# A change to a kernel

A Trainium2 kernel in raw Bass. Each change is traced through the code before it is run; then its result is given, and at the end why.

## The inputs

From the reference program:

~~~python
kernel_name = 'mk_vit_tower_d1_tok_img1024_r4_765c38'
~~~

The reference program's inputs, by name, type and shape:

~~~text
x: float32 [16, 3, 96, 96]
L0_tok_W: float32 [256, 768]
L0_tok_b: float32 [256]
L0_tok_class_token: float32 [1, 1, 256]
L0_tok_pos_embedding: float32 [1, 37, 256]
L0_attn_Wq: float32 [256, 1024]
L0_attn_bq: float32 [1024]
L0_attn_Wk: float32 [256, 1024]
L0_attn_bk: float32 [1024]
L0_attn_Wv: float32 [256, 1024]
L0_attn_bv: float32 [1024]
L0_attn_Wo: float32 [1024, 256]
L0_attn_bo: float32 [256]
L0_ffn_router_w: float32 [256, 8]
L0_ffn_router_b: float32 [8]
L0_ffn_w1: float32 [8, 256, 1024]
L0_ffn_b1: float32 [8, 1024]
L0_ffn_w2: float32 [8, 1024, 256]
L0_ffn_b2: float32 [8, 256]
~~~

## The kernel

This version passes the check below. Parts that the changes do not touch are left out, as marked.

~~~python
from contextlib import ExitStack
import concourse.bass as bass
from concourse import mybir
IMAGES, CHANNELS, SIDE, PATCH = 16, 3, 96, 16
GRID = SIDE // PATCH
SEQ = GRID * GRID + 1
TOKENS = IMAGES * SEQ
D = 256
DC = D // 128
PATCH_IN = CHANNELS * PATCH * PATCH
PC = PATCH_IN // 128
HEADS, HD = 16, 64
PAIRS = HEADS * HD // 128
EXPERTS, HIDDEN = 8, 1024
HC = HIDDEN // 128
CAP = -(-TOKENS * 5 // (EXPERTS * 4))
SLOTS = EXPERTS * CAP
HALF_SLOTS = SLOTS // 2
EMB_ROWS = SEQ + 2
LOW_ROWS = 64
ALL_ROWS = 112
TILES = [(s, min(128, TOKENS - s)) for s in range(0, TOKENS, 128)]
NT = len(TILES)
PER = 3
AT = [(s, min(PER * SEQ, TOKENS - s)) for s in range(0, TOKENS, PER * SEQ)]
W3 = PER * SEQ
HALF = TOKENS // 2
EPS = 1e-5
BIG = 2.0 ** 126
WARM_UP = 10
SPLIT = 2
RB_ROWS = 65
C_ID, C_EPS, C_TRI, C_ONE, C_SLOT, C_EXP, C_ML, C_MR, C_TOK, C_SPARE, C_END = 0, 128, 136, 264, 392, 488, 496, 608, 720, 730, 736
ROWS = 96
PARTS = 2 * EXPERTS + 2
def build(nc, patches, wT, emb, consts, wq, wk, wv, bqk, bv, wo, bo, rw, rb, w1, b1, w2, b2, out):
    f32, f32r, bf16, u32 = mybir.dt.float32, mybir.dt.float32r, mybir.dt.bfloat16, mybir.dt.uint32
    ALU, ACT, AX = mybir.AluOpType, mybir.ActivationFunctionType, mybir.AxisListType
    ctx = ExitStack()
    with ctx:
        def sem(name):
            return ctx.enter_context(nc.semaphore(name))
        arena = ctx.enter_context(nc.sbuf_tensor("arena", [128, 212736 // 4], f32))
        base = nc.sbuf_base - 212736
        at = [base]
        def region(n_bytes):
            start = at[0]
            at[0] += -(-n_bytes // 32) * 32
            assert at[0] <= base + 212736
            return start
        def sb(name, shape, dt, offset=None):
            n_bytes = 2 if dt == bf16 else 4
            for n in shape[1:]:
                n_bytes *= n
            return nc.alloc_sbuf_tensor_at(name, shape, dt, offset=region(n_bytes) if offset is None else offset)
        EXPERT_BYTES = 4 * (DC * HIDDEN + HC * D)
# ... lines 57 to 95 left out
        w1_sb = [sb(f"w1_{e}", [128, DC, HIDDEN], f32, slot_at[e]) for e in range(EXPERTS)]
# ... lines 97 to 121 left out
        b1_sb = sb("b1_sb", [128, EXPERTS, HC], f32)
# ... lines 123 to 132 left out
        first = sb("first", [128, NT, EXPERTS], f32)
# ... lines 134 to 152 left out
        bank = [ctx.enter_context(nc.psum_tensor(f"bank{i}", [128, 512], f32)) for i in range(8)]
# ... lines 154 to 160 left out
        def sems(names):
            return [sem(n) for n in names.split()]
# ... lines 163 to 173 left out
        V_ORDER = [(0, 0), (1, 0), (0, 1), (1, 1)] + [(t, half) for t in range(2, NT) for half in range(2)]
        (patch_mm, ln_T, v_mm, qk_mm, scores_mm, e_T, pv_mm, wo_mm, router_mm, count_mm, dispatch_mm, gate_mm,
         gate_T, up_mm, down_mm) = sems(
            "patch_mm ln_T v_mm qk_mm scores_mm e_T pv_mm wo_mm router_mm count_mm dispatch_mm gate_mm "
            "gate_T up_mm down_mm")
        warm_mm = sem("warm_mm")
        rb_zero, rb_high_ready, rb_low_ready, rb_ready = sems("rb_zero rb_high_ready rb_low_ready rb_ready")
        (h_ready, std_ready, lnT_hi_ready, lnT_ready, qk0_ready, exp_ready, oT_ready, gate_exp_ready,
         xe0_ready, gate_rows_ready, gelu_table, gelu_ready) = sems(
            "h_ready std_ready lnT_hi_ready lnT_ready qk0_ready exp_ready oT_ready gate_exp_ready "
            "xe0_ready gate_rows_ready gelu_table gelu_ready")
        (zeros_ready, wo_hi_ready, oT_lo_ready, bf_ready, stats_ready, mv_ready, rstd_ready, ln_ready, lnT_lo_ready, w_hi_ready, v_ready, qk1_ready,
         max_ready, inv_ready, eT_ready, h2_ready, top_ready, top_at_ready, first_ready, chosen_ready, logits_ready,
         slot_ready, p_ready, shifted_ready, gate_sum_ready, gate_inv_ready, gates_ready, gate_hi_ready,
         gate_lo_ready, xe1_ready, slot_gate_hi_ready, slot_gate_ready, hidden_hi_ready, hidden_ready) = sems(
            "zeros_ready wo_hi_ready oT_lo_ready bf_ready stats_ready mv_ready rstd_ready ln_ready lnT_lo_ready w_hi_ready v_ready qk1_ready "
            "max_ready inv_ready eT_ready h2_ready top_ready top_at_ready first_ready chosen_ready logits_ready "
            "slot_ready p_ready shifted_ready gate_sum_ready gate_inv_ready gates_ready gate_hi_ready "
            "gate_lo_ready xe1_ready slot_gate_hi_ready slot_gate_ready hidden_hi_ready hidden_ready")
        (token_no_ready, token_low_ready, token_ready, spare_ready, row_found_ready, row_at_ready, y_gated, y_blank, row_blank_ready, b2_gated) = sems(
            "token_no_ready token_low_ready token_ready spare_ready row_found_ready row_at_ready y_gated y_blank row_blank_ready b2_gated")
        zero_ready, w_lo_ready, hb_ready, norm_ready, x_hi_ready, x_lo_ready, upto_ready, w2_hi_ready, w2_lo0_ready, w2_lo1_ready, wo_lo_ready = sems(
            "zero_ready w_lo_ready hb_ready norm_ready x_hi_ready x_lo_ready upto_ready w2_hi_ready w2_lo0_ready w2_lo1_ready wo_lo_ready")
        V_BANKS, QK_BANKS, LATE_QK_BANK = [0, 1, 2], [3, 4, 7], 7
        EMBED_BANKS = range(NT)
        E_BANKS = [4, 5]
        WO_BANKS = [7, 7, 0, 7, 3]
        LNT2_BANKS = [1, 5, 1, 5, 5]
        ROUTER_BANKS = [4, 2, 4, 3, 4]
        LOGIT_COLS, COUNT_COLS = slice(0, EXPERTS), slice(EXPERTS, 2 * EXPERTS)
        XE_BANKS = [[0, 1], [2, 7]]
        GATE_BANKS = [3, 2]
        UP_BANKS, HIDDEN_BANKS, DOWN_BANKS = [4, 7], [0, 1], [5, 6]
        def lnT_bank(i):
            return bank[5 + i % 2 if i < NT else LNT2_BANKS[i - NT]]
        def out_bank(g):
            return bank[7 if g == 6 else 6]
        def score_bank(g, b):
            return bank[2 * (g % 2) + b]
        GROUPS = [(0, len(AT) - 1)] + [(0, a) for a in range(len(AT) - 1)] + [(1, a) for a in range(len(AT))]
        NG = len(GROUPS)
        QK_UNITS = [(pair, which, half) for pair in range(PAIRS // 2) for which in range(2) for half in range(2)]
        QK_UNITS += [(pair, which, half) for half in range(2) for pair in range(PAIRS // 2, PAIRS) for which in range(2)]
        EARLY = len(QK_UNITS) // 2 + 1
        LATE_PLACES = [(0, 1), (0, 2), (0, 1), (0, 1), (0, 1), (0, 1), (0, 1), (0,)]
        FIRST_LATE = len(QK_UNITS) * 3 // 4 - EARLY
        LATE_AT = {}
        for s, places in enumerate(LATE_PLACES):
            for k in places:
                LATE_AT[s, k] = EARLY + len(LATE_AT)
        assert EARLY + len(LATE_AT) == len(QK_UNITS)
        WO_STEP = NG - 2
        LOW_LAST = (WO_STEP - 3,)
        SPLIT_STEPS = (WO_STEP - 2, WO_STEP - 1)
        W_PIECES = [(2, c, half) for half in range(2) for c in range(DC)]
        W_PIECES += [(i, c, half) for half in range(2) for i in range(2) for c in range(DC)]
        V_MOVES = []
        for t, (ts, tn) in enumerate(TILES):
            for a, (s, n) in enumerate(AT):
                lo, hi = max(s, ts), min(s + n, ts + tn)
                whole = lo + max(0, hi - lo) // 16 * 16
                V_MOVES += [(t, a, x, y) for x, y in ((lo, whole), (whole, hi)) if x < y]
        V_PIECES = 4
        WO_PIECES = 4
        def late_bank(k):
            return bank[6 if k in (1, 3) else LATE_QK_BANK]
        def late_unit(step, k):
            return LATE_AT.get((step, k))
        block = ctx.enter_context(nc.Block())
        @block.sync
        def _(sp):
            for i in range(2):
                cs = slice(i * PC // 2, (i + 1) * PC // 2)
                for t in range(SPLIT):
                    sp.dma_start(patches_sb[:, t, cs, :], patches[:, t, cs, :]).then_inc(half_in[t][i], 16)
            for t in range(SPLIT, NT):
                sp.dma_start(patches_sb[:, t, :, :], patches[:, t, :, :]).then_inc(patches_in[t], 16)
                if t == SPLIT:
                    sp.dma_start(const_sb[:, 0:C_TRI], consts[:, 0:C_TRI]).then_inc(ident_in, 16)
            sp.dma_start(const_sb[:, C_TRI:C_END], consts[:, C_TRI:C_END]).then_inc(const_in, 16)
            for i, w in ((2, wv), (0, wq), (1, wk)):
                sp.dma_start(w_raw[:, i, :, :], w.rearrange("(c p) n -> p c n", p=128)).then_inc(w_in[i], 16)
                if i == 2:
                    sp.dma_start(bv_sb[:, :], bv.unsqueeze(0).to_broadcast([128, 1024])).then_inc(bv_in, 16)
            sp.dma_start(wo_sb[:, :, :], wo.rearrange("(c p) n -> p c n", p=128)).then_inc(wo_in, 16)
            sp.dma_start(bqk_sb[:, :, :], bqk).then_inc(bqk_in, 16)
            sp.dma_start(bo_sb[:, :], bo.unsqueeze(0).to_broadcast([128, D])).then_inc(bo_in, 16)
            sp.dma_start(rw_sb[:, :, :], rw.rearrange("(c p) n -> p c n", p=128)).then_inc(router_in, 16)
            sp.dma_start(rb_sb[:, :], rb.unsqueeze(0).to_broadcast([128, EXPERTS])).then_inc(router_in, 16)
            sp.dma_start(b1_sb[:, :, :], b1).then_inc(b1_in, 16)
            def load_expert(e):
                sp.dma_start(w1_sb[e][:, :, :], w1[e].rearrange("(c p) n -> p c n", p=128)).then_inc(expert_in[e], 16)
                sp.dma_start(w2_sb[e][:, :, :], w2[e].rearrange("(c p) n -> p c n", p=128)).then_inc(expert_in[e], 16)
            for t, a, first_row, end_row in V_MOVES:
                sp.wait_ge(v_ready, V_ORDER.index((t, 1)) + 1)
                sp.dma_start(v_sb[first_row - AT[a][0]:end_row - AT[a][0], a, :],
                             v_rows[first_row - TILES[t][0]:end_row - TILES[t][0], t, :]).then_inc(v_grouped, 16)
            sp.wait_ge(v_grouped, 16 * len(V_MOVES))
            load_expert(0)
            sp.wait_ge(v_mm, 2 * NT)
            sp.wait_ge(qk_mm, len(QK_UNITS))
            load_expert(1)
            sp.dma_start(b2_sb[:, :, :], b2.unsqueeze(0).to_broadcast([CAP, EXPERTS, D])).then_inc(b2_in, 16)
            sp.wait_ge(pv_mm, NG)
            load_expert(2)
            sp.wait_ge(wo_mm, NT)
            load_expert(3)
            load_expert(4)
            def set_out(t):
                s, n = TILES[t]
                sp.wait_ge(h2_ready, t + 1)
                sp.dma_start(out[s:s + n, :], h_sb[0:n, t, :]).then_inc(out_set, 16)
            for t in range(NT):
                set_out(t)
            for e, used in ((5, 0), (6, 1), (7, 2)):
                sp.wait_ge(down_mm, used + 1)
                load_expert(e)
            sp.wait_ge(out_set, 16 * NT)
            sp.wait_ge(y_added, 16 * EXPERTS)
        @block.gpsimd
        def _(pool):
            pool.memset(logits[:, :, :], 0.0).then_inc(zero_ready, 1)
            pool.memset(top8[:, :, :], 0.0).then_inc(zero_ready, 1)
            pool.memset(first[:, :, :], 0.0).then_inc(zero_ready, 1)
            pool.memset(slot[:, :, :], 0.0).then_inc(zero_ready, 1)
            pool.memset(chosen[:, :, :], 0.0).then_inc(zero_ready, 1)
# ... lines 300 to 327 left out
            def low_x(t):
                n = TILES[t][1]
                pool.wait_ge(x_hi_ready, t + 1)
                pool.tensor_tensor(x_lo[0:n, t, :], ln_sb[0:n, (NT + t) % 3, :], x_hi[0:n, t, :].bitcast(f32),
                                   ALU.subtract).then_inc(x_lo_ready, 1)
            def sum_chosen(t):
                n = TILES[t][1]
                pool.wait_ge(chosen_ready, t + 1)
                if t == 0:
                    pool.tensor_copy(chosen_upto[:, 0, :], chosen[:, 0, :]).then_inc(upto_ready, 1)
                else:
                    pool.wait_ge(upto_ready, t)
                    pool.tensor_tensor(chosen_upto[:, t, :], chosen_upto[:, t - 1, :], chosen[:, t, :],
                                       ALU.add).then_inc(upto_ready, 1)
# ... lines 342 to 350 left out
            def low_w2(e):
                cs = slice(HC // 2, HC)
                pool.wait_ge(w2_hi_ready, 2 * e + 2)
                pool.tensor_tensor(w2_lo[e][:, cs, :], w2_sb[e][:, cs, :], w2_hi[e % 2][:, cs, :].bitcast(f32),
                                   ALU.subtract).then_inc(w2_lo1_ready, 1)
            def add_y(e):
                pool.wait_ge(y_gated, e + 1)
                if e == 0:
                    pool.wait_ge(row_at_ready, 1)
                    pool.wait_ge(out_set, 16 * NT)
                else:
                    pool.wait_ge(y_added, 16 * e)
                pool.indirect_dma_start(out[:, :], bass.IndirectOffsetOnAxis(ap=row_at[:, e:e + 1], axis=0),
                                        y_sb[:, e % 2, :], None, compute_op=ALU.add).then_inc(y_added, 16)
# ... lines 365 to 373 left out
        def _(act):
            for i in range(2):
                cs = slice(i * PC // 2, (i + 1) * PC // 2)
                act.dma_start(wT_sb[:, cs, :], wT[:, cs, :]).then_inc(wT_in[i], 16)
            act.dma_start(emb_sb[:, :], emb).then_inc(emb_in, 16)
            act.wait_ge(zeros_ready, 1)
            act.activation(warm[:, :], zeros_bf[0:1, 0:1], ACT.Sqrt).then_inc(sqrt_table, 1)
            def std_of(i):
                n = TILES[i % NT][1]
                act.wait_ge(mv_ready, i + 1)
                act.activation(std[0:n, i:i + 1], mean_var[0:n, i, 1:2], ACT.Sqrt, bias=eps[0:n, :]).then_inc(std_ready, 1)
            def copy_lnT(i):
                s, n = TILES[i % NT]
                act.wait_ge(ln_T, i + 1)
                src = lnT_bank(i)[:, 0:D].rearrange("p (c n) -> p c n", c=DC)[:, :, 0:n]
                if i < NT:
                    act.activation(lnT_hi[:, :, s:s + n], src, ACT.Copy).then_inc(lnT_hi_ready, 1)
                else:
                    act.activation(lnT_sb[:, :, s:s + n], src, ACT.Copy).then_inc(lnT_ready, 1)
            def weight_high(k):
                i, c, half = W_PIECES[k]
                cols = slice(half * 512, (half + 1) * 512)
                act.wait_ge(w_in[i], 16)
                act.activation(w_hi[:, i, c, cols], w_raw[:, i, c, cols], ACT.Copy).then_inc(w_hi_ready, 1)
# ... lines 398 to 400 left out
            def copy_h(t):
                n = TILES[t][1]
                act.wait_ge(ln_ready, t + 1)
                act.activation(h_sb[0:n, t, :], bank[EMBED_BANKS[t]][0:n, 0:D], ACT.Copy).then_inc(h_ready, 1)
            def high_patches(t):
                act.wait_ge(patches_in[t], 16)
                act.activation(split_hi[:, t - SPLIT, :, :], patches_sb[:, t, :, :], ACT.Copy).then_inc(split_hi_ready, 1)
# ... lines 408 to 443 left out
            for u in range(EARLY):
                pair, which, half = QK_UNITS[u]
                act.wait_ge(qk_mm, u + 1)
                act.activation((qT_sb, kT_sb)[which][:, pair, half * HALF:(half + 1) * HALF],
                               bank[QK_BANKS[u % 3]][:, 0:HALF], ACT.Identity,
                               bias=bqk_sb[:, which, pair:pair + 1]).then_inc(qk0_ready, 1)
            def exps(g, b):
                n = AT[GROUPS[g][1]][1]
                if g >= 2 and b == 0:
                    act.wait_ge(e_T, 2 * (g - 1))
                act.wait_ge(max_ready, 2 * g + b + 1)
                for j in range(4):
                    act.activation(e_sb[0:n, g % 2, b, j, 0:n], score_bank(g, b)[0:n, j * W3:j * W3 + n], ACT.Exp,
                                   bias=neg_max[0:n, g % 2, b, j:j + 1],
                                   accum_out=row_sum[0:n, g % 2, b, j:j + 1]).then_inc(exp_ready, 1)
            def copy_oT(g):
                o, a = GROUPS[g]
                s, n = AT[a]
                act.wait_ge(pv_mm, g + 1)
                act.activation(oT_hi[:, 4 * o:4 * o + 4, s:s + n],
                               out_bank(g)[:, 0:4 * W3].rearrange("p (j n) -> p j n", j=4)[:, :, 0:n],
                               ACT.Copy).then_inc(oT_ready, 1)
# ... lines 466 to 472 left out
            def high_x(t):
                n = TILES[t][1]
                act.wait_ge(ln_ready, NT + t + 1)
                act.activation(x_hi[0:n, t, :], ln_sb[0:n, (NT + t) % 3, :], ACT.Copy).then_inc(x_hi_ready, 1)
            def copy_logits(t):
                n = TILES[t][1]
                act.wait_ge(top_at_ready, t + 1)
                act.activation(logits[0:n, t, :], bank[ROUTER_BANKS[t]][0:n, LOGIT_COLS], ACT.Copy).then_inc(logits_ready, 1)
# ... lines 481 to 499 left out
            def high_w2(e, halves=(0, 1)):
                act.wait_ge(expert_in[e], 32)
                if e == 0:
                    act.wait_ge(wo_mm, NT)
                elif e == 1:
                    act.wait_ge(dispatch_mm, 2 * NT)
                    act.wait_ge(x_lo_ready, NT)
                else:
                    act.wait_ge(down_mm, e - 1)
                for k in halves:
                    cs = slice(k * HC // 2, (k + 1) * HC // 2)
                    act.activation(w2_hi[e % 2][:, cs, :], w2_sb[e][:, cs, :], ACT.Copy).then_inc(w2_hi_ready, 1)
            std_of(NT + 4)
            high_w2(0, (0,))
# ... lines 514 to 518 left out
            act.wait_ge(shifted_ready, 1)
            act.activation(gate_exp[:, :, :], shifted[:, :, :], ACT.Exp).then_inc(gate_exp_ready, 1)
            act.wait_ge(b1_in, 16)
            act.activation(warm[:, :], b1_sb[0:1, 0, 0:1], ACT.Gelu).then_inc(gelu_table, 1)
            for half in range(2):
                act.wait_ge(dispatch_mm, 2 * NT - 1 + half)
                act.activation(xe_sb[:, 0, 4 * half:4 * half + 4, :],
                               bank[XE_BANKS[0][half]][:, 0:HALF_SLOTS].rearrange("p (e c) -> p e c", e=4),
                               ACT.Copy).then_inc(xe0_ready, 1)
                if half == 0:
                    high_w2(0, (1,))
            def gate_b2(e):
                if e == 0:
                    act.wait_ge(b2_in, 16)
                    act.wait_ge(slot_gate_ready, 1)
                act.activation(b2_sb[:, e, :], b2_sb[:, e, :], ACT.Copy, scale=slot_gate[:, e:e + 1])\
                   .then_inc(b2_gated, 1)
            for e in range(EXPERTS):
                for q in range(2):
                    act.wait_ge(up_mm, 2 * e + q + 1)
                    if e >= 1:
                        act.wait_ge(hidden_ready, 2 * (e - 1) + q + 1)
                    else:
                        act.wait_ge(xe0_ready, q + 1)
                    for k in range(4):
                        c = 4 * q + k
                        act.activation(bank[HIDDEN_BANKS[q]][:, k * CAP:(k + 1) * CAP],
                                       bank[UP_BANKS[q]][:, k * CAP:(k + 1) * CAP], ACT.Gelu, bias=b1_sb[:, e, c:c + 1]).then_inc(gelu_ready, 1)
                if e == 1:
                    for half in range(2):
                        act.wait_ge(gate_mm, half + 1)
                        act.activation(gate_rows[:, 4 * half:4 * half + 4, :],
                                       bank[GATE_BANKS[half]][0:PARTS, 0:HALF_SLOTS].rearrange("p (e c) -> p e c", e=4),
                                       ACT.Copy).then_inc(gate_rows_ready, 1)
                if e >= 2:
                    gate_b2(e - 1)
                if e + 1 < EXPERTS:
                    high_w2(e + 1)
                if e == 1:
                    gate_b2(0)
            gate_b2(EXPERTS - 1)
        @block.vector
        def _(dve):
            def moments(i):
                t = i % NT
                n = TILES[t][1]
                src = bank[EMBED_BANKS[t]][0:n, 0:D] if i < NT else h_sb[0:n, t, :]
                dve.bn_stats(stats[0:n, i, :], src).then_inc(stats_ready, 1)
                dve.wait_ge(stats_ready, i + 1)
                dve.bn_aggr(mean_var[0:n, i, :], stats[0:n, i, :]).then_inc(mv_ready, 1)
            def normalise(i):
                t = i % NT
                n = TILES[t][1]
                dve.wait_ge(std_ready, i + 1)
                dve.reciprocal(rstd[0:n, i:i + 1], std[0:n, i:i + 1]).then_inc(rstd_ready, 1)
                dve.wait_ge(rstd_ready, i + 1)
                if i >= 3:
                    dve.wait_ge(ln_T, i - 2)
                if i >= NT + 3:
# ... lines 578 to 581 left out
            def lnT_low(t):
                s, n = TILES[t]
                dve.wait_ge(lnT_hi_ready, t + 1)
                dve.tensor_tensor(lnT_lo[:, :, s:s + n],
                                  lnT_bank(t)[:, 0:D].rearrange("p (c n) -> p c n", c=DC)[:, :, 0:n],
                                  lnT_hi[:, :, s:s + n].bitcast(f32), ALU.subtract).then_inc(lnT_lo_ready, 1)
            dve.memset(zeros_bf[:, :], 0.0).then_inc(zeros_ready, 1)
            for i in range(2):
                cs = slice(i * PC // 2, (i + 1) * PC // 2)
                dve.wait_ge(wT_in[i], 16)
                dve.tensor_copy(wT_hi[:, cs, :], wT_sb[:, cs, :]).then_inc(wT_hi_ready, 1)
                dve.wait_ge(wT_hi_ready, i + 1)
                dve.tensor_tensor(wT_lo[:, cs, :], wT_sb[:, cs, :], wT_hi[:, cs, :].bitcast(f32), ALU.subtract)\
# ... lines 595 to 620 left out
            for k in range(WO_PIECES):
                cs = slice(k * PAIRS // WO_PIECES, (k + 1) * PAIRS // WO_PIECES)
                dve.tensor_copy(wo_hi[:, cs, :], wo_sb[:, cs, :]).then_inc(wo_hi_ready, 1)
            def row_max(g, b):
                n = AT[GROUPS[g][1]][1]
                dve.wait_ge(scores_mm, 2 * g + b + 1)
                if g >= 2:
                    dve.wait_ge(exp_ready, 8 * (g - 2) + 4 * (b + 1))
                dve.tensor_reduce(neg_max[0:n, g % 2, b, :],
                                  score_bank(g, b)[0:n, 0:4 * W3].rearrange("p (j n) -> p j n", j=4)[:, :, 0:n],
                                  AX.X, ALU.max, negate=True).then_inc(max_ready, 1)
            def copy_eT(g, halves=(0, 1)):
                n = AT[GROUPS[g][1]][1]
                if g >= 2:
                    dve.wait_ge(pv_mm, g - 1)
                for b in halves:
                    dve.wait_ge(e_T, 2 * g + b + 1)
                    dve.tensor_copy(eT_sb[0:n, g % 2, b, :, 0:n],
                                    bank[E_BANKS[b]][0:n, 0:4 * W3].rearrange("p (j n) -> p j n", j=4)[:, :, 0:n])\
                       .then_inc(eT_ready, 1)
            def inverse_sums(g, b):
                n = AT[GROUPS[g][1]][1]
                dve.wait_ge(exp_ready, 8 * g + 4 * (b + 1))
                if g >= 2:
                    dve.wait_ge(norm_ready, 2 * (g - 2) + b + 1)
                dve.reciprocal(row_inv[0:n, g % 2, b, :], row_sum[0:n, g % 2, b, :]).then_inc(inv_ready, 1)
            def low_oT(g):
                o, a = GROUPS[g]
                s, n = AT[a]
                dve.wait_ge(oT_ready, g + 1)
                dve.tensor_tensor(oT_lo[:, 4 * o:4 * o + 4, s:s + n],
                                  out_bank(g)[:, 0:4 * W3].rearrange("p (j n) -> p j n", j=4)[:, :, 0:n],
                                  oT_hi[:, 4 * o:4 * o + 4, s:s + n].bitcast(f32), ALU.subtract).then_inc(oT_lo_ready, 1)
            def late_qk(u):
                if u is not None:
                    pair, which, half = QK_UNITS[u]
                    dve.wait_ge(qk_mm, u + 1)
                    dve.tensor_scalar((qT_sb, kT_sb)[which][:, pair, half * HALF:(half + 1) * HALF],
                                      late_bank(u - EARLY)[:, 0:HALF], bqk_sb[:, which, pair:pair + 1], None,
                                      ALU.add).then_inc(qk1_ready, 1)
# ... lines 661 to 675 left out
            def residual(t):
                s, n = TILES[t]
                dve.wait_ge(wo_mm, t + 1)
                dve.wait_ge(hb_ready, t + 1)
                dve.tensor_tensor(h_sb[0:n, t, :], h_sb[0:n, t, :], bank[WO_BANKS[t]][0:n, 0:D], ALU.add)\
                   .then_inc(h2_ready, 1)
                dve.wait_ge(h2_ready, t + 1)
                moments(NT + t)
            def early_max(step):
                return len(AT) < step <= WO_STEP
# ... lines 686 to 742 left out
            def choose(t):
# ... lines 744 to 753 left out
                dve.scalar_tensor_tensor(chosen[0:n, t, :], expert_no[0:n, :], top_at[0:n, t, 1:2],
                                         first[0:n, t, :], ALU.is_equal, ALU.add).then_inc(chosen_ready, 1)
            def place(t):
                n = TILES[t][1]
                dve.wait_ge(count_mm, t + 1)
                dve.wait_ge(chosen_ready, t + 1)
                dve.tensor_tensor(slot[0:n, t, :], bank[ROUTER_BANKS[t]][0:n, COUNT_COLS], chosen[0:n, t, :],
                                  ALU.mult).then_inc(slot_ready, 1)
                dve.wait_ge(slot_ready, t + 1)
                step = EXPERTS if t < NT - 1 else EXPERTS // 2
                for e in range(0, EXPERTS, step):
                    dve.tensor_tensor(p_sb[0:n, t, e:e + step, :], slot_no[0:n, :].unsqueeze(1).to_broadcast([n, step, CAP]),
                                      slot[0:n, t, e:e + step].unsqueeze(2).to_broadcast([n, step, CAP]),
                                      ALU.is_equal).then_inc(p_ready, 1)
# ... lines 768 to 805 left out
            def slot_gates():
                dve.wait_ge(gate_T, 1)
                picked = bank[GATE_BANKS[0]][0:CAP, 0:EXPERTS * PARTS]
                dve.tensor_copy(slot_gate_hi[:, :], picked[:, 0::PARTS + 1]).then_inc(slot_gate_hi_ready, 1)
                dve.tensor_copy(token_low[:, :], picked[:, 2 * EXPERTS::PARTS]).then_inc(token_low_ready, 1)
                dve.wait_ge(slot_gate_hi_ready, 1)
                dve.tensor_tensor(slot_gate[:, :], slot_gate_hi[:, :], picked[:, EXPERTS::PARTS + 1], ALU.add)\
                   .then_inc(slot_gate_ready, 1)
                dve.wait_ge(token_low_ready, 1)
                dve.tensor_tensor(token[:, :], token_low[:, :], picked[:, 2 * EXPERTS + 1::PARTS], ALU.add)\
                   .then_inc(token_ready, 1)
                dve.wait_ge(token_ready, 1)
                dve.tensor_scalar(spare_row[:, :], token[:, :], 0.0, spare[0:CAP, :], ALU.is_equal, ALU.mult)\
                   .then_inc(spare_ready, 1)
                dve.wait_ge(spare_ready, 1)
                dve.scalar_tensor_tensor(row_found[:, :], token[:, :], -1.0, spare_row[:, :], ALU.add, ALU.add)\
                   .then_inc(row_found_ready, 1)
                dve.wait_ge(row_found_ready, 1)
                dve.wait_ge(row_blank_ready, 1)
                dve.tensor_copy(row_at[0:CAP, :], row_found[:, :]).then_inc(row_at_ready, 1)
            def split_hidden(e):
                for q in range(2):
                    cs = slice(q * HC // 2, (q + 1) * HC // 2)
                    dve.wait_ge(gelu_ready, 8 * e + 4 * (q + 1))
                    if e >= 2:
                        dve.wait_ge(down_mm, e - 1)
                    hidden = bank[HIDDEN_BANKS[q]][:, 0:4 * CAP].rearrange("p (k c) -> p k c", k=4)
                    dve.tensor_copy(hidden_hi[:, e % 2, cs, :], hidden).then_inc(hidden_hi_ready, 1)
                    dve.wait_ge(hidden_hi_ready, 2 * e + q + 1)
                    dve.tensor_tensor(hidden_lo[:, e % 2, cs, :], hidden, hidden_hi[:, e % 2, cs, :].bitcast(f32),
                                      ALU.subtract).then_inc(hidden_ready, 1)
            def low_w2(e):
                cs = slice(0, HC // 2)
                dve.wait_ge(w2_hi_ready, 2 * e + 1)
                dve.tensor_tensor(w2_lo[e][:, cs, :], w2_sb[e][:, cs, :], w2_hi[e % 2][:, cs, :].bitcast(f32),
                                  ALU.subtract).then_inc(w2_lo0_ready, 1)
            dve.memset(y_sb[64:ROWS, :, :], 0.0).then_inc(y_blank, 1)
            low_w2(0)
            split_hidden(0)
            dve.tensor_scalar(row_at[:, :], ones[0:ROWS, 0:EXPERTS], spare[0:ROWS, :], -1.0, ALU.mult, ALU.add)\
               .then_inc(row_blank_ready, 1)
            for e in range(EXPERTS):
                if e + 1 < EXPERTS:
                    split_hidden(e + 1)
                if e == 0:
                    low_w2(1)
                    slot_gates()
                    dve.wait_ge(y_blank, 1)
                dve.wait_ge(down_mm, e + 1)
                dve.wait_ge(b2_gated, e + 1)
                if e >= 2:
                    dve.wait_ge(y_added, 16 * (e - 1))
                dve.scalar_tensor_tensor(y_sb[0:CAP, e % 2, :], bank[DOWN_BANKS[e % 2]][0:CAP, 0:D], slot_gate[:, e:e + 1],
                                         b2_sb[:, e, :], ALU.mult, ALU.add).then_inc(y_gated, 1)
                if e + 2 < EXPERTS:
                    low_w2(e + 2)
        @block.tensor
        def _(pe):
            mm = pe.matmul
            def embed_half(t, half):
                n = TILES[t][1]
                dst = bank[EMBED_BANKS[t]][0:n, 0:D]
                pe.wait_ge(half_in[t][half], 16)
                pe.wait_ge(wT_in[half], 16)
                for c in range(half * PC // 2, (half + 1) * PC // 2):
                    mm(dst, patches_sb[:, t, c, 0:n], wT_sb[:, c, :], start=c == 0, stop=False)
            def embed(t):
                n = TILES[t][1]
# ... lines 874 to 878 left out
                for c in range(PC):
                    mm(dst, hi[:, c, :], wT_hi[:, c, :], start=c == 0, stop=False)
                    mm(dst, hi[:, c, :], wT_lo[:, c, :], start=False, stop=False)
                if t == SPLIT:
                    pe.wait_ge(split_lo0_ready, 1)
# ... lines 884 to 887 left out
            def add_rows(t):
                s, n = TILES[t]
                dst = bank[EMBED_BANKS[t]][0:n, 0:D]
                mm(dst, sel_r[:, s:s + n], emb_parts[:, :], start=False, stop=True).then_inc(patch_mm, 1)
            def transpose_ln(i):
                t = i % NT
# ... lines 894 to 903 left out
                for c in range(DC):
                    last = pe.transpose(lnT_bank(i)[:, c * 128:c * 128 + n], ln_sb[0:n, i % 3, c * 128:(c + 1) * 128],
                                        ident[0:n, 0:n])
                last.then_inc(ln_T, 1)
            def project_v(u):
                t, half = V_ORDER[u]
# ... lines 910 to 916 left out
                for c in range(DC):
                    parts = ((lnT_hi, w_hi[:, 2, c, cols]), (lnT_hi, wv_lo[:, c, cols]), (lnT_lo, w_hi[:, 2, c, cols]))
                    for k, (x, w) in enumerate(parts):
                        last = mm(bank[V_BANKS[u % 3]][0:n, :], x[:, c, s:s + n], w,
                                  start=c == 0 and k == 0, stop=c == DC - 1 and k == 2)
                last.then_inc(v_mm, 1)
            def project_qk(u):
                if u is None:
# ... lines 925 to 941 left out
                for c in range(DC):
                    hi, lo = w_hi[:, which, c, rows], wqk_lo[pair // 4][:, which, c, lo_rows]
                    for k, (w, x) in enumerate(((hi, lnT_hi), (hi, lnT_lo), (lo, lnT_hi))):
                        last = mm(dst, w, x[:, c, tokens], start=c == 0 and k == 0, stop=c == DC - 1 and k == 2)
                last.then_inc(qk_mm, 1)
            pe.wait_ge(zeros_ready, 1)
            for _ in range(WARM_UP):
                last = mm(bank[7][:, :], zeros_bf[:, 0:128], zeros_bf[:, :], start=True, stop=True)
            last.then_inc(warm_mm, 1)
            for half in range(2):
                for t in range(SPLIT):
# ... lines 953 to 976 left out
            def scores(g):
# ... lines 978 to 987 left out
                for j in range(4):
                    for b, rows in enumerate(both):
                        last = mm(score_bank(g, b)[0:n, j * W3:j * W3 + n], qT_sb[rows, 4 * o + j, s:s + n],
                                  kT_sb[rows, 4 * o + j, s:s + n], start=not masked, stop=j == 3 or not masked)
                        if j == 3:
                            last.then_inc(scores_mm, 1)
            def transpose_e(g, halves=(0, 1)):
                n = AT[GROUPS[g][1]][1]
                for b in halves:
                    pe.wait_ge(norm_ready, 2 * g + b + 1)
                    if g >= 1:
                        pe.wait_ge(eT_ready, 2 * (g - 1) + b + 1)
                    for j in range(4):
                        last = pe.transpose(bank[E_BANKS[b]][0:n, j * W3:j * W3 + n], e_sb[0:n, g % 2, b, j, 0:n],
                                            ident[0:n, 0:n])
                    last.then_inc(e_T, 1)
            def weigh_v(g):
                o, a = GROUPS[g]
# ... lines 1006 to 1013 left out
                for j in range(4):
                    for b in range(2):
                        head = 2 * (4 * o + j) + b
                        last = mm(out_bank(g)[64 * b:64 * b + 64, j * W3:j * W3 + n],
                                  v_sb[0:n, a, head * HD:(head + 1) * HD], eT_sb[0:n, g % 2, b, j, 0:n],
                                  start=True, stop=True)
                last.then_inc(pv_mm, 1)
            def project_out(t, part):
                s, n = TILES[t]
# ... lines 1023 to 1036 left out
                if part == 1:
                    last.then_inc(wo_mm, 1)
            def route(t):
                s, n = TILES[t]
# ... lines 1041 to 1050 left out
                for c in range(DC):
                    mm(dst, lnT_sb[:, c, s:s + n], rw_sb[:, c, :], start=c == 0, stop=False)
                mm(dst, ones_bf[0:RB_ROWS, 0:n], rb_parts[:, :], start=False, stop=True).then_inc(router_mm, 1)
            def count(t):
                n = TILES[t][1]
                pe.wait_ge(logits_ready, t + 1)
                pe.wait_ge(chosen_ready, t + 1)
                dst = bank[ROUTER_BANKS[t]][0:n, COUNT_COLS]
                if t:
                    pe.wait_ge(upto_ready, t)
                    mm(dst, ones_bf[:, 0:n], chosen_upto[:, t - 1, :], start=True, stop=False)
                mm(dst, upto_bf[0:n, 0:n], chosen[0:n, t, :], start=t == 0, stop=True).then_inc(count_mm, 1)
            def dispatch(t, halves=(0, 1)):
                n = TILES[t][1]
                pe.wait_ge(x_lo_ready, t + 1)
                for half in halves:
                    pe.wait_ge(p_ready, t + 1 if t < NT - 1 else t + 1 + half)
                    for c in range(DC):
                        for part in (x_hi, x_lo):
                            last = mm(bank[XE_BANKS[c][half]][:, 0:HALF_SLOTS], part[0:n, t, c * 128:(c + 1) * 128],
                                      p_sb[0:n, t, 4 * half:4 * half + 4, :].rearrange("p e c -> p (e c)"),
                                      start=t == 0 and part is x_hi, stop=t == NT - 1 and part is x_lo)
                    last.then_inc(dispatch_mm, 1)
            def slot_gate_rows():
                pe.wait_ge(slot_ready, NT)
                pe.wait_ge(gate_lo_ready, 1)
                pe.wait_ge(token_no_ready, 1)
                for half in range(2):
                    for t, (s, n) in enumerate(TILES):
                        last = mm(bank[GATE_BANKS[half]][0:PARTS, 0:HALF_SLOTS], gate_parts[0:n, t, :],
                                  p_sb[0:n, t, 4 * half:4 * half + 4, :].rearrange("p e c -> p (e c)"),
                                  start=t == 0, stop=t == NT - 1)
                    last.then_inc(gate_mm, 1)
            def slot_gate_cols():
                pe.wait_ge(gate_rows_ready, 2)
                for e in range(EXPERTS):
                    last = pe.transpose(bank[GATE_BANKS[0]][0:CAP, e * PARTS:(e + 1) * PARTS], gate_rows[:, e, :],
                                        ident[0:PARTS, 0:PARTS])
                last.then_inc(gate_T, 1)
            for step in range(NG):
                if step == 0:
# ... lines 1092 to 1145 left out
            project_out(4, 1)
            transpose_ln(NT + 3)
            count(2)
            pe.wait_ge(slot_ready, 2)
            pe.wait_ge(h2_ready, 4)
            pe.wait_ge(lnT_ready, 3)
            dispatch(0)
            route(3)
            dispatch(1, (0,))
            transpose_ln(NT + 4)
            dispatch(1, (1,))
            route(4)
            count(3)
            dispatch(2)
            dispatch(3, (0,))
            count(4)
            dispatch(3, (1,))
            dispatch(4)
            def up(e):
                pe.wait_ge(expert_in[e], 32)
                if e % 4 == 0:
                    pe.wait_ge(xe0_ready, e // 4 + 1)
                    pe.wait_ge(xe1_ready, e // 4 + 1)
                for q in range(2):
                    if e >= 1:
                        pe.wait_ge(gelu_ready, 8 * (e - 1) + 4 * (q + 1))
                    elif q == 0:
                        pe.wait_ge(slot_ready, NT)
                    else:
                        pe.wait_ge(xe1_ready, 2)
                    for k in range(4):
                        hc = 4 * q + k
                        for c in range(DC):
                            last = mm(bank[UP_BANKS[q]][:, k * CAP:(k + 1) * CAP], w1_sb[e][:, c, hc * 128:(hc + 1) * 128],
                                      xe_sb[:, c, e, :], start=c == 0, stop=c == DC - 1)
                    last.then_inc(up_mm, 1)
            def down(e):
                if e == 1:
                    pe.wait_ge(oT_lo_ready, NG)
                if e >= 2:
                    pe.wait_ge(y_gated, e - 1)
                for c in range(HC):
                    if c % (HC // 2) == 0:
                        k = c // (HC // 2)
                        pe.wait_ge(hidden_ready, 2 * e + k + 1)
                        pe.wait_ge((w2_lo0_ready, w2_lo1_ready)[k], e + 1)
                    hi, lo = hidden_hi[:, e % 2, c, :], hidden_lo[:, e % 2, c, :]
                    for k, (x, w) in enumerate(((hi, w2_hi[e % 2]), (hi, w2_lo[e]), (lo, w2_hi[e % 2]))):
                        last = mm(bank[DOWN_BANKS[e % 2]][0:CAP, 0:D], x, w[:, c, :],
                                  start=c == 0 and k == 0, stop=c == HC - 1 and k == 2)
                last.then_inc(down_mm, 1)
            up(0)
            up(1)
            slot_gate_rows()
            down(0)
            slot_gate_cols()
            for e in range(1, EXPERTS):
                if e + 1 < EXPERTS:
                    up(e + 1)
                down(e)
def constants():
    import numpy as np
    c = np.zeros((128, C_END), np.float32)
    c[:, C_ID:C_ID + 128] = np.eye(128)
    c[:, C_TRI:C_TRI + 128] = np.triu(np.ones((128, 128)))
    c[:, C_ONE:C_ONE + 128] = 1.0
    c[:, C_SLOT:C_SLOT + CAP] = np.arange(1, CAP + 1)
    c[:, C_EXP:C_EXP + EXPERTS] = np.arange(EXPERTS)
    c[:, C_EPS] = EPS
    for t in range(NT):
        c[:, C_TOK + 2 * t] = np.arange(1, 129)
        c[:, C_TOK + 2 * t + 1] = 128 * t
    c[:, C_SPARE] = TOKENS + 1 + np.arange(128)
    for i in range(PER):
        mine = slice(i * SEQ, (i + 1) * SEQ)
        for row in (i, 64 + i):
            c[row, C_ML:C_ML + W3][mine] = 1.0
            c[row, C_MR:C_MR + W3] = -BIG
            c[row, C_MR:C_MR + W3][mine] = 0.0
    sel = np.zeros((EMB_ROWS, SEQ), np.float32)
    for i in range(SEQ):
        sel[i, i] = 1.0
        sel[SEQ if i else SEQ + 1, i] = 1.0
    return c, sel
def kernel(x, L0_tok_W, L0_tok_b, L0_tok_class_token, L0_tok_pos_embedding, L0_attn_Wq, L0_attn_bq, L0_attn_Wk,
# ... lines 1231 to 1259 left out
    args = [nc.dram_tensor(k, a.shape, mybir.dt.from_np(a.dtype), kind="ExternalInput").ap() for k, a in arrays.items()]
    out = nc.dram_tensor("out", (TOKENS + ROWS, D), mybir.dt.float32, kind="ExternalOutput").ap()
# ... lines 1262 to 1265 left out
~~~

## The check

Each version is built for the chip and then run in the instruction-level simulator with its race detector on. The run must end, and the outputs must be finite and agree with the reference within bounds. A version can fail by a data race, a semaphore race, a deadlock, NaN or inf, wrong values, a read of memory that it has not written, or a refusal by the build. The simulator fills memory that was never written with NaN and refuses most reads of bytes that still belong to an earlier tile.

## Change 1, to the kernel above

~~~diff
--- before.py
+++ after.py
@@ -204,6 +204,7 @@
         XE_BANKS = [[0, 1], [2, 7]]
         GATE_BANKS = [3, 2]
         UP_BANKS, HIDDEN_BANKS, DOWN_BANKS = [4, 7], [0, 1], [5, 6]
+        HIDDEN_PIECES = [[(0, 4), (4, 8)]] * (EXPERTS - 1) + [[(0, 4), (4, 6), (6, 8)]]
         def lnT_bank(i):
             return bank[5 + i % 2 if i < NT else LNT2_BANKS[i - NT]]
         def out_bank(g):
@@ -534,14 +535,18 @@
                 act.activation(b2_sb[:, e, :], b2_sb[:, e, :], ACT.Copy, scale=slot_gate[:, e:e + 1])\
                    .then_inc(b2_gated, 1)
             for e in range(EXPERTS):
-                for q in range(2):
-                    act.wait_ge(up_mm, 2 * e + q + 1)
+                if e == EXPERTS - 1:
+                    gate_b2(e - 1)
+                    gate_b2(e)
+                for i, (first, end) in enumerate(HIDDEN_PIECES[e]):
+                    q = first // 4
+                    act.wait_ge(up_mm, 2 * e + i + 1)
                     if e >= 1:
                         act.wait_ge(hidden_ready, 2 * (e - 1) + q + 1)
                     else:
                         act.wait_ge(xe0_ready, q + 1)
-                    for k in range(4):
-                        c = 4 * q + k
+                    for c in range(first, end):
+                        k = c % 4
                         act.activation(bank[HIDDEN_BANKS[q]][:, k * CAP:(k + 1) * CAP],
                                        bank[UP_BANKS[q]][:, k * CAP:(k + 1) * CAP], ACT.Gelu, bias=b1_sb[:, e, c:c + 1]).then_inc(gelu_ready, 1)
                 if e == 1:
@@ -550,13 +555,12 @@
                         act.activation(gate_rows[:, 4 * half:4 * half + 4, :],
                                        bank[GATE_BANKS[half]][0:PARTS, 0:HALF_SLOTS].rearrange("p (e c) -> p e c", e=4),
                                        ACT.Copy).then_inc(gate_rows_ready, 1)
-                if e >= 2:
+                if 2 <= e < EXPERTS - 1:
                     gate_b2(e - 1)
                 if e + 1 < EXPERTS:
                     high_w2(e + 1)
                 if e == 1:
                     gate_b2(0)
-            gate_b2(EXPERTS - 1)
         @block.vector
         def _(dve):
             def moments(i):
@@ -823,15 +827,17 @@
                 dve.wait_ge(row_found_ready, 1)
                 dve.wait_ge(row_blank_ready, 1)
                 dve.tensor_copy(row_at[0:CAP, :], row_found[:, :]).then_inc(row_at_ready, 1)
-            def split_hidden(e):
-                for q in range(2):
-                    cs = slice(q * HC // 2, (q + 1) * HC // 2)
-                    dve.wait_ge(gelu_ready, 8 * e + 4 * (q + 1))
+            def split_hidden(e, pieces=(0, 1)):
+                for i in pieces:
+                    first, end = HIDDEN_PIECES[e][i]
+                    cs = slice(first, end)
+                    dve.wait_ge(gelu_ready, 8 * e + end)
                     if e >= 2:
                         dve.wait_ge(down_mm, e - 1)
-                    hidden = bank[HIDDEN_BANKS[q]][:, 0:4 * CAP].rearrange("p (k c) -> p k c", k=4)
+                    hidden = bank[HIDDEN_BANKS[first // 4]][:, first % 4 * CAP:((end - 1) % 4 + 1) * CAP]\
+                        .rearrange("p (k c) -> p k c", k=end - first)
                     dve.tensor_copy(hidden_hi[:, e % 2, cs, :], hidden).then_inc(hidden_hi_ready, 1)
-                    dve.wait_ge(hidden_hi_ready, 2 * e + q + 1)
+                    dve.wait_ge(hidden_hi_ready, 2 * e + i + 1)
                     dve.tensor_tensor(hidden_lo[:, e % 2, cs, :], hidden, hidden_hi[:, e % 2, cs, :].bitcast(f32),
                                       ALU.subtract).then_inc(hidden_ready, 1)
             def low_w2(e):
@@ -851,6 +857,8 @@
                     low_w2(1)
                     slot_gates()
                     dve.wait_ge(y_blank, 1)
+                if e == EXPERTS - 1:
+                    split_hidden(e, (2,))
                 dve.wait_ge(down_mm, e + 1)
                 dve.wait_ge(b2_gated, e + 1)
                 if e >= 2:
@@ -1161,20 +1169,22 @@
             count(4)
             dispatch(3, (1,))
             dispatch(4)
-            def up(e):
+            def up(e, pieces=(0, 1)):
                 pe.wait_ge(expert_in[e], 32)
                 if e % 4 == 0:
                     pe.wait_ge(xe0_ready, e // 4 + 1)
                     pe.wait_ge(xe1_ready, e // 4 + 1)
-                for q in range(2):
+                for i in pieces:
+                    first, end = HIDDEN_PIECES[e][i]
+                    q = first // 4
                     if e >= 1:
                         pe.wait_ge(gelu_ready, 8 * (e - 1) + 4 * (q + 1))
                     elif q == 0:
                         pe.wait_ge(slot_ready, NT)
                     else:
                         pe.wait_ge(xe1_ready, 2)
-                    for k in range(4):
-                        hc = 4 * q + k
+                    for hc in range(first, end):
+                        k = hc % 4
                         for c in range(DC):
                             last = mm(bank[UP_BANKS[q]][:, k * CAP:(k + 1) * CAP], w1_sb[e][:, c, hc * 128:(hc + 1) * 128],
                                       xe_sb[:, c, e, :], start=c == 0, stop=c == DC - 1)
@@ -1184,11 +1194,12 @@
                     pe.wait_ge(oT_lo_ready, NG)
                 if e >= 2:
                     pe.wait_ge(y_gated, e - 1)
+                first_chunks = [first for first, end in HIDDEN_PIECES[e]]
                 for c in range(HC):
+                    if c in first_chunks:
+                        pe.wait_ge(hidden_ready, 2 * e + first_chunks.index(c) + 1)
                     if c % (HC // 2) == 0:
-                        k = c // (HC // 2)
-                        pe.wait_ge(hidden_ready, 2 * e + k + 1)
-                        pe.wait_ge((w2_lo0_ready, w2_lo1_ready)[k], e + 1)
+                        pe.wait_ge((w2_lo0_ready, w2_lo1_ready)[c // (HC // 2)], e + 1)
                     hi, lo = hidden_hi[:, e % 2, c, :], hidden_lo[:, e % 2, c, :]
                     for k, (x, w) in enumerate(((hi, w2_hi[e % 2]), (hi, w2_lo[e]), (lo, w2_hi[e % 2]))):
                         last = mm(bank[DOWN_BANKS[e % 2]][0:CAP, 0:D], x, w[:, c, :],
@@ -1202,6 +1213,8 @@
             for e in range(1, EXPERTS):
                 if e + 1 < EXPERTS:
                     up(e + 1)
+                elif e == EXPERTS - 1:
+                    up(e, (2,))
                 down(e)
 def constants():
     import numpy as np
~~~

### Trace

1. The diff, in order.
 - Host: `HIDDEN_PIECES` gives experts 0 to 6 the pieces (0,4),(4,8), and expert 7 the pieces (0,4),(4,6),(6,8).
 - ScalarE: for e = 7, `gate_b2(6)` and `gate_b2(7)` move ahead of the Gelus. The Gelus run by piece, on banks 4/7 (read) and 0/1 (write), with `up_mm`, `hidden_ready` and `gelu_ready`. The trailing `gate_b2` goes.
 - VectorE: `split_hidden` works by piece on `hidden_hi`, `hidden_lo` and banks 0/1. Piece 2 of expert 7 is issued in trip e = 7.
 - TensorE: `up` works by piece into banks 4/7. `down` waits per piece. `up(7, (2,))` sits between `down(6)` and `down(7)`.

2. New names. `first` is also the SBUF tensor `first`. In the act body it becomes a function local, assigned by the loop before its use; no printed act line reads the tensor. In `split_hidden` and `up` it is local to the nested function, so `choose` on VectorE and the memset on GpSimd still see the tensor. `first_chunks` uses a comprehension variable. No clash appears in the printed lines.

3. Slices. TOKENS = 592, so CAP = ceil(2960/32) = 93, and four chunks are 372 fp32 columns, inside one bank of 512. For piece (4,6), `first % 4 * CAP` = 0 and `((end - 1) % 4 + 1) * CAP` = 186, with k = 2. For (6,8) the slice is 186 to 372, with k = 2. Chunk slices 4:6 and 6:8 of `hidden_hi` match in shape. For experts 0 to 6 the slices are 0 to 372, as before.

4. Counts. `up_mm`: experts 0 to 6 leave 14, and expert 7 adds 15, 16 and 17; ScalarE waits for `2 * e + i + 1` = 15, 16, 17. `gelu_ready`: 56 before expert 7, then 60, 62, 64; VectorE waits for `8 * e + end` = 60, 62, 64. `hidden_hi_ready` and `hidden_ready` go 14, then 15, 16, 17; `down(7)` has `first_chunks` = [0, 4, 6] and waits for 15, 16, 17. At e = 0 the values are 1 and 2 for `up_mm`, 4 and 8 for `gelu_ready`; at e = 3 they are 7 and 8, 28 and 32. Each semaphore is raised by one engine, in its order, so the counts are consistent.

5. `gate_b2` order: 0 after the e = 1 Gelus, then 1 to 5 in trips 2 to 6, then 6 and 7 in trip 7. `b2_gated` therefore still rises in expert order, and VectorE waits for `e + 1`. Each call scales a distinct `b2_sb[:, e, :]`, and the waits on `b2_in` and `slot_gate_ready` stay in the e = 0 call, which runs first.

6. Can the engines block one another? TensorE in trip 6 issues `up(7)` pieces 0 and 1, then `down(6)`, which needs `hidden_ready` 14 and `y_gated` 5. VectorE in trip 6 runs pieces 0 and 1 of expert 7, needing `gelu_ready` 62, which needs `up_mm` 16, issued before `down(6)`. VectorE then waits for `down_mm` 7. In trip 7 TensorE runs piece 2, ScalarE reaches 64, VectorE splits it, and `down(7)` sees 17. There is no cycle.

7. Reuse of the same columns from expert 6. `up(7, (2,))` waits for `gelu_ready >= 8 * 6 + 8 = 56`, so expert 6's reads of bank 7 are over. ScalarE's piece 2 waits for `hidden_ready >= 14`, so expert 6's reads of bank 1 are over. `hidden_hi[:, 1, ...]` waits for `down_mm` 6, which is expert 5's use. Bytes are guarded.

8. Is bank 7 guarded within expert 7? Pieces 1 and 2 both have q = 1, hence `UP_BANKS[1]` = bank 7. After `up_mm` = 16 ScalarE reads columns 0 to 185 of bank 7, raising `gelu_ready` to 61 and 62. TensorE's piece 2 writes columns 186 to 371 of the same bank on all partitions. Its only waits are `expert_in[7]` and `gelu_ready >= 56`; it would need 62. Between the two stands `down(6)` in the TensorE queue, whose waits are `y_gated` 5, `hidden_ready` 13 and 14, and the `w2_lo` counts 7. None of these follows the Gelus of expert 7. So a TensorE write and a ScalarE read of one bank are unordered. The Trainium skill's PSUM page says such a pair in one bank and quadrant collides even on disjoint columns, and asks for a guard by bank, not by address. Before the change, one `up` filled the bank and the next waited for all its Gelus, so the pair could not meet.

9. Is bank 1 guarded within expert 7? ScalarE's piece 2 writes columns 186 to 371 of bank 1 after `up_mm` 17 and `hidden_ready` 14. VectorE's piece 1 reads columns 0 to 185 of bank 1, twice, and finishes at `hidden_ready` 16. ScalarE does not wait for 16, and `up_mm` 17 does not depend on it either, since `up(7, (2,))` waits on no VectorE event of expert 7. This is a second unordered pair on one bank: ScalarE write, VectorE read.

10. Could timing hide both? After `down_mm` 6, ScalarE has `high_w2(7)` (two copies of 1024 elements, about 2 µs), two `gate_b2` calls, then six Gelus, over 4 µs in all. TensorE meanwhile has twelve short matmuls of `up(7)` and the 24 of `down(6)`, a similar length. VectorE then still has its four split operations behind `gelu_ready` 60 and 62, while piece 2 of `up` is only four matmuls. An overlap is plausible in either bank, and no wait excludes it.

11. Does the `start=True` of piece 2 in bank 7 harm piece 1? It clears written bits, not data, and piece 1's groups have already ended with `stop`. The values stay.

12. Weighing. Counts, slices and progress hold, and values would be right. The fault is the split of one bank between a producer and a consumer without a bank-level wait: first bank 7 (TensorE against ScalarE), then bank 1 (ScalarE against VectorE). The forecast is a PSUM bank conflict reported as a data race; the doubt is whether the detector judges by the missing order or by actual overlap.

Verdict before the run: it fails with a data race (chance of passing: 29 in 100).

### Result

The version failed with a data race.

~~~text
PsumBankConflict: PSUM bank conflict (core 0): PE WRITE(bank7) and the earlier Activation READ(bank7) both use PSUM bank 7, partitions 0-31, and nothing orders them: the earlier instruction is Activation instruction #279 and engine PE is only synchronized with Activation instructions through #268.
Prior Instruction I-897 : ACT Activation out=[dt.float32@bank1_set+93:[[512, 128], [1, 93]]] in=[dt.float32@bank7_set+93:[[512, 128], [1, 93]], dt.float32@b1_sb_126_set+61:[[64, 128], [1, 1]], 1, 0] func=ActivationFunctionType.Gelu  update:S[gelu_ready]++1
Current Instruction I-3030 :  PE Matmult wait:S[gelu_ready]>=56 out=[dt.float32@bank7_set+186:[[512, 128], [1, 93]]] in=[dt.float32@xe_sb_75_set+651:[[1488, 128], [1, 93]], dt.float32@w1_7_86_set+768:[[2048, 128], [1, 128]]] start_tensor_calc=True stop_tensor_calc=False tile_size=(128, 128) tile_position=(0, 0) 
~~~

## Trying a fix

Step 8 found this: I-3030 writes columns 186 on of bank 7 after `gelu_ready>=56`, unordered with Gelu I-897 at column 93. Step 9's bank 1 pair is the same slip. Piece 2 needs its own banks; 3 and 2 are finished, and extra waits would serialise the pieces.

~~~diff
--- before.py
+++ after.py
@@ -204,5 +204,5 @@
         XE_BANKS = [[0, 1], [2, 7]]
         GATE_BANKS = [3, 2]
-        UP_BANKS, HIDDEN_BANKS, DOWN_BANKS = [4, 7], [0, 1], [5, 6]
+        UP_BANKS, HIDDEN_BANKS, DOWN_BANKS = [4, 7, 3], [0, 1, 2], [5, 6]
         HIDDEN_PIECES = [[(0, 4), (4, 8)]] * (EXPERTS - 1) + [[(0, 4), (4, 6), (6, 8)]]
         def lnT_bank(i):
@@ -548,6 +548,6 @@
                     for c in range(first, end):
                         k = c % 4
-                        act.activation(bank[HIDDEN_BANKS[q]][:, k * CAP:(k + 1) * CAP],
-                                       bank[UP_BANKS[q]][:, k * CAP:(k + 1) * CAP], ACT.Gelu, bias=b1_sb[:, e, c:c + 1]).then_inc(gelu_ready, 1)
+                        act.activation(bank[HIDDEN_BANKS[i]][:, k * CAP:(k + 1) * CAP],
+                                       bank[UP_BANKS[i]][:, k * CAP:(k + 1) * CAP], ACT.Gelu, bias=b1_sb[:, e, c:c + 1]).then_inc(gelu_ready, 1)
                 if e == 1:
                     for half in range(2):
@@ -835,5 +835,5 @@
                     if e >= 2:
                         dve.wait_ge(down_mm, e - 1)
-                    hidden = bank[HIDDEN_BANKS[first // 4]][:, first % 4 * CAP:((end - 1) % 4 + 1) * CAP]\
+                    hidden = bank[HIDDEN_BANKS[i]][:, first % 4 * CAP:((end - 1) % 4 + 1) * CAP]\
                         .rearrange("p (k c) -> p k c", k=end - first)
                     dve.tensor_copy(hidden_hi[:, e % 2, cs, :], hidden).then_inc(hidden_hi_ready, 1)
@@ -1187,5 +1187,5 @@
                         k = hc % 4
                         for c in range(DC):
-                            last = mm(bank[UP_BANKS[q]][:, k * CAP:(k + 1) * CAP], w1_sb[e][:, c, hc * 128:(hc + 1) * 128],
+                            last = mm(bank[UP_BANKS[i]][:, k * CAP:(k + 1) * CAP], w1_sb[e][:, c, hc * 128:(hc + 1) * 128],
                                       xe_sb[:, c, e, :], start=c == 0, stop=c == DC - 1)
                     last.then_inc(up_mm, 1)
~~~

Piece 2 shares no bank with pieces 0 and 1. VectorE's gate reads of bank 3 precede the `y_gated` counts that `down(6)` awaits, and ScalarE passed `gate_mm` 2 before writing bank 2; its own earlier read of bank 2 precedes `gate_rows_ready` 2, which TensorE awaits in `slot_gate_cols` before it raises the `up_mm` 17 that ScalarE waits for. Indices equal `q` for experts 0 to 6, and no count changes. The remaining risk is a use of bank 2 or 3 in left-out lines, or another unordered access that the first message hid. Chance of passing: 88 in 100.

The patched version passed the check.

The run confirms that no conflict is left in banks 7 and 1, nor a new one in banks 3 and 2; the patched version was not run on a chip. The patch cures the fault by separating the banks, adds no wait, and gives up no part of the change. It takes two banks that expert 7 otherwise leaves idle in the printed lines. Its bank 2 part, for step 9's pair, was not tested alone. That banks 3 and 2 are finished rested partly on left-out lines.

## Why change 1 failed

The rule that decides the case is the message's: two engines that use one PSUM bank on the same 32-partition quadrant need an order between them, whatever columns they touch. The Trainium skill's PSUM page agrees: overlapping TensorE writes and ScalarE reads of one bank and quadrant collide on a chip, disjoint columns included, and the reads mostly return wrong data. The missing order permits that harm; the overlap in time was not run.

Before the change, one piece filled each bank, and `8 * (e - 1) + 4 * (q + 1)` covered every Gelu read of its last use.

The trace in hindsight. The forecast was right, and step 8 decided it. The timing estimate of step 10 was not needed, because the message turns on "nothing orders them". That settles step 12's doubt whether missing order is enough.

Step 9's second pair, ScalarE writing bank 1 while VectorE reads it, is sound in the code, but no run reported it. The patched version does not have it, since piece 2's Gelus go to bank 2.

To carry over. When a change splits one PSUM bank's work into pieces that different engines produce and consume, check that the second piece's write is ordered against the first piece's reads in that same bank wherever they share a 32-partition quadrant, even where the columns are disjoint, or give the piece a bank of its own. A wait value kept from the unsplit loop (here 56) may cover only the previous use of the bank.
